# A change to a kernel

A Trainium2 kernel in raw Bass. Each change is traced through the code before it is run; then its result is given, and at the end why.

## The inputs

From the reference program:

~~~python
kernel_name = 'mk_gnn_resnorm_d4_gnn_r32_a93b61'
~~~

The reference program's inputs, by name, type and shape:

~~~text
x: float32 [3125, 256]
src: int32 [50000]
dst: int32 [50000]
edge_attr_50: float32 [50000, 50]
edge_type_2: int32 [50000]
edge_weight: float32 [50000]
L1_gnn_query: float32 [64, 256]
L1_gnn_gate_w1: float32 [512, 256]
L1_gnn_gate_b1: float32 [256]
L1_gnn_gate_w2: float32 [256, 256]
L1_gnn_gate_b2: float32 [256]
L1_gnn_W1: float32 [2, 768, 512]
L1_gnn_q1: float32 [512, 4]
L1_gnn_k1: float32 [512, 4]
L1_gnn_b1: float32 [512]
L1_gnn_W2: float32 [2, 512, 512]
L1_gnn_q2: float32 [512, 4]
L1_gnn_k2: float32 [512, 4]
L1_gnn_b2: float32 [512]
L1_gnn_W3: float32 [2, 512, 128]
L1_gnn_q3: float32 [128, 1]
L1_gnn_k3: float32 [128, 1]
L1_gnn_b3: float32 [128]
L1_gnn_proj_w: float32 [128, 256]
L1_gnn_proj_b: float32 [256]
L2_gnn_aw_W: float32 [256, 256]
L2_gnn_aw_b: float32 [256]
L2_gnn_m1_W: float32 [50, 256]
L2_gnn_m1_b: float32 [256]
L2_gnn_m2_W: float32 [256, 256]
L2_gnn_m2_b: float32 [256]
L2_gnn_o1_W: float32 [256, 256]
L2_gnn_o1_b: float32 [256]
L2_gnn_o2_W: float32 [256, 256]
L2_gnn_o2_b: float32 [256]
L3_gnn_W: float32 [256, 256]
L3_gnn_b: float32 [256]
~~~

## The kernel

This version passes the check below. Parts that the changes do not touch are left out, as marked.

~~~python
from contextlib import ExitStack
import numpy as np
import concourse.bass as bass
from concourse import mybir
F32 = mybir.dt.float32
I32 = mybir.dt.int32
ALU = mybir.AluOpType
ACT = mybir.ActivationFunctionType
AX = mybir.AxisListType
N, E, D = 3125, 50000, 256
P = 125
NT, ET = N // P, E // P
EC = 100
NEC = ET // EC
K = 64
R = 2 * K
# ... lines 17 to 21 left out
NCOL = (STAGES + 2) * G
LV = 6
U = 16
HF = 4
Q4 = U // HF
STEPS = ET + NT - 1
KS = -(-STEPS // U) * U
NODE_SHIFT = 0.5 / P - 0.5
T = 12
NS = KS // T
# ... lines 32 to 37 left out
def host_constants():
# ... lines 39 to 48 left out
    part, heads = np.arange(H4), np.zeros((H4, 8 + T), np.float32)
# ... lines 50 to 54 left out
class Mem:
# ... lines 56 to 64 left out
    def sb(self, name, shape, dt=F32):
        return self.ctx.enter_context(self.nc.sbuf_tensor(f"{self.phase}_{name}_sb", shape, dt))
    def ps(self, name, shape=(128, 512)):
        return self.ctx.enter_context(self.nc.psum_tensor(f"{self.phase}_{name}_ps", list(shape), F32))
    def sem(self, name):
        self.sems.append(self.nc.alloc_semaphore(f"{self.phase}_{name}"))
        return self.sems[-1]
EP, EF = 125, 400
SUBS = 4
WIN = 8
NF = 4
BATCH, NBATCH = 25, 5
SPLIT = 13
def layer0_list(nc, mem, dr, col, turns):
# ... lines 79 to 82 left out
    sn, cs, one = (mem.sb(n, [EP, EF]) for n in ("sn", "cs", "one"))
# ... lines 84 to 87 left out
    offset, total, first = mem.sb("offset", [EP, 1]), mem.sb("total", [EP, 1]), mem.sb("first", [EP, 1])
# ... lines 89 to 105 left out
     packed, added, rho_made, rho_turned, rho_copied, stored) = (mem.sem(n) for n in (
         "landed", "angles", "sines", "ranked", "counted", "wins", "win_made", "plane_made", "turned", "copied",
         "dve_picked", "packed", "added", "rho_made", "rho_turned", "rho_copied", "stored"))
    vec = nc.vector
# ... lines 110 to 115 left out
    with nc.Block() as block:
# ... lines 117 to 126 left out
        def _(dve):
# ... lines 128 to 233 left out
            def gather(b):
                for h in range(2):
# ... lines 236 to 238 left out
                    _, starts = nc.values_load_multi_w_load_instructions(
                        window[0:1, first_row:first_row + n], engines=(mybir.EngineType.DVE,), min_val=0,
                        max_val=(NCOL - WIN) * NF)
                    flat = acc[:].rearrange("k c f -> k (c f)")
                    for r in range(n):
                        here = flat[:, bass.ds(starts[r], WIN * NF)]
# ... lines 245 to 319 left out
def layer0_turn(nc, mem, dr, col, turns, mt):
# ... lines 321 to 344 left out
    vec = nc.vector
# ... lines 346 to 350 left out
    with nc.Block() as block:
        @block.sync
        def _(sp):
# ... lines 354 to 357 left out
            def load(group, q):
                rows = dr["rho"].rearrange("c r -> (c r)")[bass.ds(group * (G * R), G * R)]
                sp.dma_start(rb[q][:].rearrange("p g r -> p (g r)"), rows.partition_broadcast(128)).then_inc(
                    (sems["rb_in0"], sems["rb_in1"])[q], 16)
# ... lines 362 to 575 left out
    k["part"] = mem.sb("k_part", [1, NS, T // HF], I32)
    k["etile"] = mem.sb("k_etile", [1, KS + U], I32)
# ... lines 578 to 584 left out
    k["first"] = mem.sb("k_first", [EC, NEC], I32)
# ... lines 586 to 588 left out
def edge_order(nc, mem, dr, keep):
# ... lines 590 to 600 left out
    cut, one = mem.sb("cut", shape), mem.sb("one", shape)
# ... lines 602 to 617 left out
    landed, floats, counted, placed = (mem.sem("o_" + n) for n in ("landed", "floats", "counted", "placed"))
    stored, back, turned, copied = (mem.sem("o_" + n) for n in ("stored", "back", "turned", "copied"))
    member, summed, taken, cosine = (mem.sem("o_" + n) for n in ("member", "summed", "taken", "cosine"))
    local, ends_made, dl_turned, dl_copied, masked, mask_out = (mem.sem("o_" + n) for n in (
        "local", "ends_made", "dl_turned", "dl_copied", "masked", "mask_out"))
    vec = nc.vector
    def tiles(name):
        return dr[name].rearrange("(c p l) -> p c l", p=EC, l=P)
    with nc.Block() as block:
# ... lines 627 to 649 left out
        def _(pool):
            pool.wait_ge(found, 1)
            for t in range(NT):
                nc.gpsimd.indirect_dma_start(
                    out=near_i[:, t, :], out_offset=None, in_=dr["dst"].rearrange("(e l) -> e l", l=P),
                    in_offset=bass.IndirectOffsetOnAxis(ap=tile_i[:, t:t + 1], axis=0)).then_inc(near_in, 16)
        @block.vector
        def _(dve):
# ... lines 658 to 663 left out
            vec.memset(keep["etile"][:], 0)
# ... lines 665 to 669 left out
            vec.tensor_copy(keep["first"][:], f["dst"][:, :, 0])
# ... lines 671 to 753 left out
                    vec.tensor_tensor(keep["part"][:], apart[:], ends_of[:, :, :, 0], ALU.max)
# ... lines 755 to 763 left out
                    vec.tensor_copy(keep["etile"][0:1, 0:KS], ps[0:1, :]).then_inc(taken, 1)
# ... lines 765 to 808 left out
            for n in range(-(-NS // 4)):
                dve.wait_ge(dl_turned, n + 1)
                count = min(4, NS - 4 * n)
# ... lines 812 to 838 left out
        def _(pe):
# ... lines 840 to 848 left out
            for n, src in enumerate((gapb, one, d1, row, f["src"], cut, eid)):
# ... lines 850 to 853 left out
                last.then_inc(summed, 1)
# ... lines 855 to 877 left out
def source_order(nc, mem, dr, keep, gate):
    src, tile, lane = mem.sb("src", [P, ET]), mem.sb("tile", [P, ET]), mem.sb("lane", [P, ET])
    hot, running = mem.sb("hot", [P, NT, ET]), mem.sb("running", [P, NT, ET])
    before, count, base = mem.sb("before", [P, NT]), mem.sb("count", [P, NT]), mem.sb("base", [P, NT])
    place, step = mem.sb("place", [P, ET]), mem.sb("step", [P, ET])
# ... lines 883 to 887 left out
    landed, blanked, cleared, counted, totals, spread, started, passed, listed = (mem.sem(n) for n in (
        "landed", "blanked", "cleared", "counted", "totals", "spread", "begun", "passed", "listed"))
# ... lines 890 to 892 left out
    vec, mm, pr = nc.vector, nc.tensor.matmul, gate["pr"]
    LOADS = PROJECTION_LOADS + 5
    with nc.Block() as block:
# ... lines 896 to 912 left out
        def _(pe):
            pe.wait_ge(landed, 32)
            pe.wait_ge(counted, 1)
            mm(ps_total[0:NT, 0:1], count[:], ones[:, 0:1], start=True, stop=True).then_inc(totals, 1)
# ... lines 917 to 1020 left out
def group_edges(nc, pool, dr, keep, tiles, sem):
    for t in tiles:
        nc.gpsimd.indirect_dma_start(
            out=dr["grouped"], out_offset=bass.IndirectOffsetOnAxis(ap=keep["place"][:, t:t + 1], axis=0),
            in_=keep["value"][:, t, :], in_offset=None).then_inc(sem, 16)
def put_queries(nc, qe, keep, t, qsb, sem):
    nc.gpsimd.indirect_dma_start(
        out=qe, out_offset=bass.IndirectOffsetOnAxis(ap=keep["q_row"][:, t:t + 1], axis=0),
        in_=qsb[:, t].rearrange("p r h -> p (r h)"), in_offset=None).then_inc(sem, 16)
def node_tiles(nc, keep, first, count):
    _, tiles = nc.values_load_multi_w_load_instructions(keep["nk"][0:1, bass.ds(first, count)], engines=(mybir.EngineType.DVE,),
                                                        min_val=0, max_val=NT - 1)
    return tiles
def part_tiles(nc, keep, s, engine):
    parts = T // HF
    _, values = nc.values_load_multi_w_load_instructions(
        keep["part"][:].rearrange("o s p -> o (s p)")[:, bass.ds(s * parts, parts)], engines=(engine,), min_val=0, max_val=NT)
    return values
def attention(nc, mem, dr, keep, agg, heads, width, layer):
    H, W = heads, width // heads
    F, HT, PART = H * (W + 1), heads * T, P * 2 * heads
# ... lines 1042 to 1046 left out
    gx = mem.sb("gx", [P, 3, T, F + H])
    qs = mem.sb("qs", [P, KS, H])
    first = mem.sb("first", [EC, NEC, 2, H])
# ... lines 1050 to 1055 left out
    sel = mem.sb("sel", [P, 1, T // HF, HF, P])
# ... lines 1057 to 1059 left out
    hot = mem.sb("hot", [H4, 8 + T])
# ... lines 1061 to 1074 left out
    (landed, held, first_in, edge_in, spread, q_summed, q_taken, blank, cleared) = (nm(n) for n in (
        "landed", "held", "first_in", "edge_in", "spread", "q_summed", "q_taken", "blank", "cleared"))
    cut_made, cut_out = nm("cut_made"), [nm(f"cut_out{p}") for p in range(T // HF)]
    x_in, m_in = [nm(f"x{q}") for q in range(3)], [nm(f"m{q}") for q in range(3)]
    (scored, score_turned, ends_made, ends_listed, carried, carry_turned, ready, exped, grown_made, weights_turned,
     weights_made, mask_used, parted, acted, summed, added) = (nm(n) for n in (
         "scored", "score_turned", "ends_made", "ends_listed", "carried", "carry_turned", "ready", "exped", "grown_made",
         "weights_turned", "weights_made", "mask_used", "parted", "acted", "summed", "added"))
    vec, mm = nc.vector, nc.tensor.matmul
    PARTS = T // HF
    with nc.Block() as block:
        @block.gpsimd
        def _(pool):
            for c in range(NEC):
                nc.gpsimd.indirect_dma_start(
                    out=first[:, c].rearrange("p r h -> p (r h)"), out_offset=None, in_=q_table,
                    in_offset=bass.IndirectOffsetOnAxis(ap=keep["first"][:, c:c + 1], axis=0)).then_inc(first_in, 16)
            for step in range(STEPS):
                q, j = step // T % 3, step % T
                if step >= 3 * T and step % HF == 0:
                    pool.wait_ge(summed, step - 2 * T + HF)
                nc.gpsimd.indirect_dma_start(
                    out=gx[:, q, j, :], out_offset=None, in_=table, in_offset=bass.IndirectOffsetOnAxis(
                        ap=keep["row_step"][:, step:step + 1], axis=0)).then_inc(x_in[q], 16)
        @block.sync
        def _(sp):
# ... lines 1101 to 1105 left out
            sp.dma_start(hot[:], dr["c_heads"]).then_inc(landed, 16)
# ... lines 1107 to 1111 left out
            def store_cuts(s):
                for p in range(PARTS):
                    sp.wait_ge(cut_made, s * PARTS + p + 1)
                    sp.dma_start(dr["hots"][:, bass.ds((s * T + p * HF) * P, HF * P)], cuts[:, p].rearrange("p j n -> p (j n)")).then_inc(
# ... lines 1116 to 1131 left out
        def _(act):
            def weights(s):
                act.wait_ge(ready, s + 1)
                nc.scalar.activation(wexp[:], dw[:], ACT.Exp).then_inc(exped, 1)
            def scale(s, q):
                act.wait_ge(weights_made, s + 1)
                for j in range(T):
                    for h in range(H - 1 if j < shared * HF else H):
                        here = gx[:, q, j, h * (W + 1):(h + 1) * (W + 1)]
# ... lines 1141 to 1158 left out
        def _(pe):
# ... lines 1160 to 1185 left out
            def sums(s, q, p, together):
                n = s * T + p * HF
                for j in range(HF):
                    if together:
                        b, flags = p, dict(start=(j == 0), stop=(j == HF - 1))
                        if j == 0:
                            pe.wait_ge(added, n + 1)
                    else:
                        b, flags = (p + j) % 3, dict(start=True, stop=True)
                        pe.wait_ge(added, n + (1 if j < 2 else HF + j - 1))
                    pe.wait_ge(acted, n + j + 1)
                    for half in range(banks):
                        at = p * HF + j
                        last = mm(psa[b][0:P, half, 0:BF], sel[:, 0, p, j, :], gx[:, q, at, half * BF:(half + 1) * BF],
                                  **flags)
                    last.then_inc(summed, 1)
                if not together:
                    pe.wait_ge(added, n + 2 * HF + 1)
            pe.nop().then_inc(summed, T)
# ... lines 1205 to 1242 left out
        def _(dve):
# ... lines 1244 to 1267 left out
            for n in range(HF + 1):
                dve.nop().then_inc(added, 1)
            dve.wait_ge(q_taken, H)
            def score(s, q, landings):
                missing = KS - STEPS if isinstance(s, int) and s == NS - 1 else 0
                dve.wait_ge(x_in[q], landings * (16 * T) - 16 * missing)
# ... lines 1274 to 1277 left out
            def spread_in_tiles(s, q, landings):
                dve.wait_ge(m_in[q], landings * 16)
# ... lines 1280 to 1284 left out
                vec.tensor_tensor(lhs[:], hot[0:HT, 0:H].unsqueeze(1).broadcast_to([HT, 2, H]),
                                  both[:, P - 1:P + 1].unsqueeze(2).broadcast_to([HT, 2, H]), ALU.mult).then_inc(ends_made, 1)
            def spread_over_tiles(s):
                here = bass.ds(s * T, T)
# ... lines 1289 to 1297 left out
                vec.tensor_tensor(wide[:], carry[:].unsqueeze(2).broadcast_to([H, 2, H, T]),
                                  ident[0:H, 0:H].unsqueeze(1).unsqueeze(3).broadcast_to([H, 2, H, T]), ALU.mult).then_inc(
                                      carried, 1)
            def shift(s, q):
# ... lines 1302 to 1310 left out
                dve.nop().then_inc(ready, 1)
# ... lines 1312 to 1321 left out
            def hot_nodes(s, p):
                dve.wait_ge(summed, s * T + p * HF + HF)
# ... lines 1324 to 1326 left out
            def last_head(s, q, p, loads=False):
                tiles = None
                if p < shared:
                    here = gx[:, q, p * HF:p * HF + HF, (H - 1) * (W + 1):F]
# ... lines 1331 to 1342 left out
            def add(n, b, tile, steps):
                dve.wait_ge(summed, n + steps + T)
                here = agg[:, bass.ds(tile, 1), 0:F].rearrange("p o (b f) -> p (o b) f", b=banks)
                vec.tensor_tensor(here, psa[b][0:P, :, 0:BF], here, ALU.add).then_inc(added, steps)
                dve.drain()
            def grow_and_add(n, tile, steps):
                dve.wait_ge(summed, n + steps + T)
                here = agg[:, bass.ds(tile, 1), 0:F].rearrange("p o f -> p (o f)")
# ... lines 1351 to 1354 left out
                last.then_inc(added, steps)
# ... lines 1356 to 1370 left out
            def block_of(s, i, q, ahead):
                nxt, later = (q + 1) % 3, (q + 2) % 3
# ... lines 1373 to 1415 left out
    vec = nc.vector
# ... lines 1417 to 1426 left out
    vec = nc.vector
# ... lines 1428 to 1458 left out
def table_row(pr, xsb, r):
    H, W = pr["heads"], pr["width"] // pr["heads"]
# ... lines 1461 to 1464 left out
def nodes_gate(nc, mem, dr, keep, mt, gate):
    LAST, GN, RING = len(GROUPS) - 1, 4, 3
# ... lines 1467 to 1485 left out
    vec, mm = nc.vector, nc.tensor.matmul
    HALVES = [(g, GROUPS[g][a:a + 2]) for g in range(LAST + 1) for a in range(0, len(GROUPS[g]), 2)]
# ... lines 1488 to 1492 left out
    with nc.Block() as block:
# ... lines 1494 to 1640 left out
        def _(act):
# ... lines 1642 to 1647 left out
            def hidden(g):
                n = len(GROUPS[g]) * P
                act.wait_ge(gh_made, g + 1)
                for o in range(2):
                    last = nc.scalar.activation(ght[:, o, 0:n], psg[:, o, 0:n], ACT.Relu, bias=gc[:, o:o + 1])
                last.then_inc(ght_made, 1)
# ... lines 1654 to 1674 left out
        def _(dve):
            def residual(k):
# ... lines 1677 to 1679 left out
                here = slice(some.start, some.stop)
                vec.tensor_tensor(xn[:, here], psy[0:P, 0:len(some), :], xn[:, here], ALU.add).then_inc(y_taken, 1)
# ... lines 1682 to 1740 left out
def nodes_attend(nc, mem, dr, keep, agg, bias, names, width, heads, first):
    F, H = width, heads
    FW, RING, RAW, AHEAD = F + H, 3, 4, 3
# ... lines 1744 to 1758 left out
    vec, mm = nc.vector, nc.tensor.matmul
    xw = (dr["xw"] if H == 4 else dr["xw1"]).rearrange("(r n) c -> n r c", r=2)
    SCATTERS, BEFORE = (3, 6 * NT) if first else (2, 9 * NT)
    with nc.Block() as block:
        @block.sync
        def _(sp):
            sp.dma_start(bb[:], dr[bias].partition_broadcast(P)).then_inc(bias_in, 16)
            sp.dma_start(ident[:], dr["c_ident"]).then_inc(ident_in, 16)
            def load_kept(t):
                if t >= RAW:
                    sp.wait_ge(kept_used, t - RAW + 1)
                sp.dma_start(kept[:, t % RAW, :], rows(dr["h1"], t)).then_inc(kept_in[t % RAW], 16)
# ... lines 1771 to 1833 left out
        def _(act):
            def take_turned(t):
# ... lines 1836 to 1838 left out
                nc.scalar.activation(ht[:, t % 2].rearrange("p b n -> p (b n)"), pst[t % 2][:, 0:4 * P],
                                     ACT.Relu if first else ACT.Copy).then_inc(ht_made, 1)
# ... lines 1841 to 1850 left out
            def keep_rows(t):
                if first:
                    act.wait_ge(raw_made, t + 1)
                    act.dma_start(rows(dr["h1"], t), raw[:, t % RAW, :]).then_inc(kept_out[t % RAW], 16)
            def fold_kept(t):
                if not first and t < NT:
# ... lines 1857 to 1869 left out
            if first:
# ... lines 1871 to 1873 left out
        def _(dve):
            def attend(t):
                here = agg[:, t, 0:4 * 129].rearrange("p (h c) -> p h c", c=129)
                if t >= RAW:
                    dve.wait_ge(turned, t - RAW + 1)
                    if first:
                        dve.wait_ge(kept_out[t % RAW], 16 * (t // RAW))
                for h in range(4):
                    last = vec.scalar_tensor_tensor(raw[:, t % RAW, 128 * h:128 * h + 128], here[:, h, 0:128], den[:, t, h:h + 1],
                                                    bb[:, 128 * h:128 * h + 128], ALU.mult, ALU.add)
                if first:
# ... lines 1885 to 1905 left out
            vec.tensor_scalar(den[:], agg[:, 0:NT, 0:4 * 129].rearrange("p t (h c) -> p t h c", c=129)[:, :, :, 128], 1e-16, None,
# ... lines 1907 to 1922 left out
def nodes_mix(nc, mem, dr, keep, agg):
    LAST, GN = len(GROUPS) - 1, 4
# ... lines 1925 to 1940 left out
    x_in, grouped = mem.sem("x_in"), mem.sem("grouped")
    h2_out = [mem.sem(f"h2_out{q}") for q in range(2)]
    vec, mm = nc.vector, nc.tensor.matmul
# ... lines 1944 to 1947 left out
    with nc.Block() as block:
        @block.sync
        def _(sp):
# ... lines 1951 to 1956 left out
            for g in range(LAST + 1):
                if g:
                    sp.wait_ge(x_in, 32 * g)
                sp.dma_start(xa[:, tiles(g)], by_node("x0", g)).then_inc(x_in, 16)
                sp.dma_start(xb[:, tiles(g)], by_node("x1", g)).then_inc(x_in, 16)
            for g in range(LAST + 1):
# ... lines 1963 to 1965 left out
                sp.dma_start(by_node("h2", g), hsb[:, g % 2, 0:len(GROUPS[g])]).then_inc(h2_out[g % 2], 16)
# ... lines 1967 to 1970 left out
        def _(pool):
            nc.gpsimd.memset(power[:], -0.5).then_inc(powered, 1)
            pool.wait_ge(powered, 1)
            def root(out, x, g, made, done):
                n = len(GROUPS[g])
                pool.wait_ge(made, g + 1)
# ... lines 1977 to 2063 left out
        def _(dve):
            vec.memset(idle[:], 1.0)
            vec.tensor_scalar(den[:], agg[:, 0:NT, 128], 1e-16, None, ALU.add)
# ... lines 2067 to 2071 left out
            def attend(g):
                if g >= 2:
                    dve.wait_ge(turned, g - 1)
                for j, t in enumerate(GROUPS[g]):
                    last = vec.scalar_tensor_tensor(raw[:, g % 2, j, :], agg[:, t, 0:128], den[:, t:t + 1], b3[:], ALU.mult,
                                                    ALU.add)
                last.then_inc(raw_made, 1)
            def outer_bias(g):
                dve.wait_ge(x_in, 32 * (g + 1))
                vec.tensor_tensor(xa[:, tiles(g)], xa[:, tiles(g)], pb[:].unsqueeze(1).broadcast_to([P, len(GROUPS[g]), D]), ALU.add)
            def take_table(g):
# ... lines 2083 to 2086 left out
                vec.tensor_tensor(hsb[:, g % 2, 0:n], psh[0:P, 0:n, :], ab[:].unsqueeze(1).broadcast_to([P, n, D]), ALU.add).then_inc(
# ... lines 2088 to 2104 left out
                    vec.bn_stats(stats[:, t, :], xb[:, t, :])
                dve.drain()
                for t in GROUPS[g]:
                    vec.bn_aggr(mv[:, t, :], stats[:, t, :])
                dve.drain()
                vec.tensor_scalar(var[:, tiles(g)], mv[:, tiles(g), 1], 1e-5, None, ALU.add).then_inc(var_made, 1)
            def scale(g):
                dve.wait_ge(rsd_made, g + 1)
                for t in GROUPS[g]:
                    last = vec.tensor_scalar(xa[:, t, :], xb[:, t, :], mv[:, t, 0:1], rsd[:, t:t + 1], ALU.subtract, ALU.mult)
                last.then_inc(x2_made, 1)
            attend(0)
            attend(1)
            outer_bias(0)
            dve.drain()
            for g in range(LAST + 2):
                if g <= LAST:
                    squares(g)
                if g:
                    scale(g - 1)
                if g <= LAST:
                    residual(g)
                if g + 1 < LAST:
                    attend(g + 2)
                if g < LAST:
                    outer_bias(g + 1)
# ... lines 2131 to 2229 stand in the diff
                for x, lg, _ in parts:
                    nc.scalar.activation(lg[:], x, ACT.Abs)
                act.drain()
                for x, lg, _ in parts:
                    nc.scalar.activation(lg[:], lg[:], ACT.Exp, scale=-1.0)
                act.drain()
                for x, lg, made in parts[::-1]:
# ... lines 2237 to 2305 stand in the diff
    stats, mv = mem.sb("stats", [P, NT, 6]), mem.sb("mv", [P, NT, 2])
    w1, w2, w3 = (mem.sb(n, [128, 2, D]) for n in ("w1", "w2", "w3"))
    b1, half = mem.sb("b1", [128, 2]), mem.sb("half", [128, 1])
    b2, b3 = mem.sb("b2", [P, D]), mem.sb("b3", [P, D])
    ident = mem.sb("ident", [128, 128])
    at, lg, f1, h1 = (mem.sb(n, [128, 2, GN * P]) for n in ("at", "lg", "f1", "h1"))
    x3t, hs = mem.sb("x3t", [128, 2, GN * P]), mem.sb("hs", [P, 2, GN, D + 1])
    xr = mem.sb("xr", [P, NT, D])
    psa, psf = mem.ps("a", [128, 2, 512]), mem.ps("f", [128, 2, 512])
    pso, psh = mem.ps("o", [128, GN, D]), mem.ps("h", [128, GN, D])
    (landed, powered, blank, turned, at_made, hid, log_made, f1_made, h1_made, o_made, o_taken, var_made, rsd_made, x3_made,
     x3_turned, x3t_made, table, h3_made, x3_out, x_in) = (mem.sem(n) for n in (
         "landed", "powered", "blank", "turned", "at_made", "hid", "log_made", "f1_made", "h1_made", "o_made", "o_taken",
         "var_made", "rsd_made", "x3_made", "x3_turned", "x3t_made", "table", "h3_made", "x3_out", "x_in"))
    grouped = mem.sem("grouped")
    h3_out = [mem.sem(f"h3_out{q}") for q in range(2)]
    vec, mm = nc.vector, nc.tensor.matmul
    def tiles(g):
        return slice(GROUPS[g].start, GROUPS[g].stop)
    def by_node(name, g):
        return dr[name].rearrange("(t p) c -> p t c", p=P)[:, tiles(g)]
    with nc.Block() as block:
        @block.sync
        def _(sp):
            with nc.allow_non_contiguous_dma(reason="a short vector"):
# ... lines 2331 to 2336 left out
            for g in range(LAST + 1):
                if g:
                    sp.wait_ge(x_in, 16 * g)
                sp.dma_start(xr[:, tiles(g)], by_node("x2", g)).then_inc(x_in, 16)
# ... lines 2341 to 2360 left out
        def _(pe):
            def turn(g):
# ... lines 2363 to 2366 left out
                for j, t in enumerate(GROUPS[g]):
                    for b in range(2):
                        last = nc.tensor.transpose(psa[:, b, j * P:j * P + P], agg[:, t, 128 * b:128 * b + 128], ident[0:P, 0:P])
                last.then_inc(turned, 1)
            def hidden(g):
                n = len(GROUPS[g]) * P
                pe.wait_ge(at_made, g + 1)
                if g:
                    pe.wait_ge(f1_made, g)
                for o in range(2):
                    for b in range(2):
                        last = mm(psf[:, o, 0:n], w1[:, b, 128 * o:128 * o + 128], at[:, b, 0:n], start=(b == 0), stop=(b == 1))
                last.then_inc(hid, 1)
            def outer(g):
                pe.wait_ge(h1_made, g + 1)
                if g:
                    pe.wait_ge(o_taken, g)
                for j in range(len(GROUPS[g])):
                    for b in range(2):
                        last = mm(pso[0:P, j, :], h1[:, b, j * P:j * P + P], w2[:, b, :], start=(b == 0), stop=(b == 1))
# ... lines 2387 to 2407 left out
            hidden(0)
            turn(1)
            for g in range(LAST + 2):
                if g < LAST:
                    hidden(g + 1)
# ... lines 2413 to 2420 left out
        def _(act):
# ... lines 2422 to 2424 left out
            def take_turned(g):
                n = len(GROUPS[g]) * P
                act.wait_ge(turned, g + 1)
                if g:
                    act.wait_ge(hid, g)
                nc.scalar.copy(at[:, :, 0:n], psa[:, :, 0:n]).then_inc(at_made, 1)
            def log(g):
                n = len(GROUPS[g]) * P
                act.wait_ge(f1_made, g + 1)
                nc.scalar.activation(lg[:, :, 0:n], f1[:, :, 0:n], ACT.Abs)
                act.drain()
                nc.scalar.activation(lg[:, :, 0:n], lg[:, :, 0:n], ACT.Exp, scale=-1.0)
                act.drain()
                nc.scalar.activation(lg[:, :, 0:n], lg[:, :, 0:n], ACT.Ln, scale=0.5, bias=half[:]).then_inc(log_made, 1)
# ... lines 2439 to 2445 left out
            log(0)
            take_turned(1)
            for g in range(LAST + 2):
                if g < LAST:
                    log(g + 1)
# ... lines 2451 to 2455 left out
        def _(dve):
# ... lines 2457 to 2461 left out
            def bias(g):
                n = len(GROUPS[g]) * P
                dve.wait_ge(hid, g + 1)
# ... lines 2465 to 2468 left out
            def soft(g):
# ... lines 2470 to 2473 left out
                vec.scalar_tensor_tensor(h1[:, :, 0:n], f1[:, :, 0:n], 0.0, lg[:, :, 0:n], ALU.max, ALU.add).then_inc(h1_made, 1)
                dve.drain()
            def residual(g):
                n = len(GROUPS[g])
                dve.wait_ge(o_made, g + 1)
                dve.wait_ge(x_in, 16 * (g + 1))
# ... lines 2480 to 2493 left out
            def outer_bias(g):
                dve.wait_ge(x_in, 16 * (g + 1))
                vec.tensor_tensor(xr[:, tiles(g)], xr[:, tiles(g)], b2[:].unsqueeze(1).broadcast_to([P, len(GROUPS[g]), D]), ALU.add)
            def take_table(g):
# ... lines 2498 to 2501 left out
                vec.tensor_tensor(hs[:, g % 2, 0:n, 0:D], psh[0:P, 0:n, :], b3[:].unsqueeze(1).broadcast_to([P, n, D]), ALU.add).then_inc(
# ... lines 2503 to 2517 left out
def source_mean(nc, mem, dr, keep, agg):
    W, RING = D + 1, 4
    HALVES = STEPS // HF
    TURNS, LEFT = divmod(HALVES, RING)
    gx = mem.sb("gx", [P, RING, HF, W])
    grouped = mem.sb("grouped", [P, KS, 2], I32)
    lane, sel = mem.sb("lane", [P, KS]), mem.sb("sel", [P, 2, HF, P])
# ... lines 2525 to 2529 left out
    listed, landed, x3_in, sel_made, summed, added, var_made, root_made, made, done = (mem.sem(n) for n in (
        "listed", "landed", "x3_in", "sel_made", "summed", "added", "var_made", "root_made", "made", "done"))
    x_in = [mem.sem(f"x{q}") for q in range(RING)]
    vec = nc.vector
# ... lines 2534 to 2536 left out
    with nc.Block() as block:
        @block.sync
        def _(sp):
# ... lines 2540 to 2543 left out
            for g in range(NT // GROUP):
                sp.wait_ge(made, g + 1)
# ... lines 2546 to 2549 left out
        def _(pool):
            pool.wait_ge(listed, 16)
            for step in range(STEPS):
                h, j = step // HF, step % HF
                if h >= RING and j == 0:
                    pool.wait_ge(summed, (h - RING + 2) * HF)
                nc.gpsimd.indirect_dma_start(
                    out=gx[:, h % RING, j, :], out_offset=None, in_=dr["h3"], in_offset=bass.IndirectOffsetOnAxis(
                        ap=grouped[:, step, 0:1], axis=0)).then_inc(x_in[h % RING], 16)
        @block.tensor
        def _(pe):
            pe.nop().then_inc(summed, HF)
            def sums(h, i, q):
                pe.wait_ge(sel_made, h + 1)
                pe.wait_ge(added, h + 1)
                pe.wait_ge(x_in[q], i * (16 * HF) + 16 * HF)
                for j in range(HF):
                    nc.tensor.matmul(pss[q % 2][0:P, j, 0:W], sel[:, q % 2, j, :], gx[:, q, j, :], start=True,
                                     stop=True).then_inc(summed, 1)
            with pe.Fori(0, TURNS) as i:
                for q in range(RING):
                    sums(i * RING + q, i, q)
            for q in range(LEFT):
                sums(TURNS * RING + q, TURNS, q)
# ... lines 2574 to 2578 left out
        def _(dve):
            def pick(h, q):
                vec.tensor_tensor(sel[:, q % 2], iota[0:P, 0:P].unsqueeze(1).broadcast_to([P, HF, P]),
                                  lane[:, bass.ds(h * HF, HF)].unsqueeze(2).broadcast_to([P, HF, P]),
                                  ALU.is_equal).then_inc(sel_made, 1)
            def add(h, q):
                _, tiles = nc.values_load_multi_w_load_instructions(
                    keep["bucket"][0:1, bass.ds(h * HF, HF)], engines=(mybir.EngineType.DVE,), min_val=0, max_val=NT - 1)
                for j in range(HF):
                    dve.wait_ge(summed, h * HF + (HF + j + 1))
                    here = agg[:, bass.ds(tiles[j], 1), 0:W].rearrange("p o f -> p (o f)")
                    vec.tensor_tensor(here, pss[q % 2][0:P, j, 0:W], here, ALU.add)
                    dve.drain()
                dve.nop().then_inc(added, 1)
            for t in range(0, NT + 1, 13):
                vec.memset(agg[:, t:t + 13, 0:W], 0.0)
            dve.nop().then_inc(added, 2)
# ... lines 2596 to 2601 left out
            with dve.Fori(0, TURNS - 1) as i:
# ... lines 2603 to 2605 left out
            for h in range((TURNS - 1) * RING, HALVES):
# ... lines 2607 to 2609 left out
            vec.tensor_scalar(inv[:], agg[:, 0:NT, D], 1.0, None, ALU.max)
# ... lines 2611 to 2614 left out
            for t in range(NT):
                vec.scalar_tensor_tensor(x3[:, t, :], agg[:, t, 0:D], inv[:, t:t + 1], x3[:, t, :], ALU.mult, ALU.add)
# ... lines 2617 to 2627 left out
            for t in range(NT):
                last = vec.tensor_scalar(res[:, t, :], x3[:, t, :], mv[:, t, 0:1], root[:, t:t + 1], ALU.subtract, ALU.mult)
                if t % GROUP == GROUP - 1:
                    last.then_inc(made, 1)
def build(nc, dr):
# ... lines 2633 to 2636 left out
        dr[name] = nc.dram_tensor("scratch_" + name, shape, F32, kind="Internal").ap()
    dr["hots"] = nc.dram_tensor("scratch_hots", (P, KS * P), F32, kind="Internal").ap()
    dr["grouped"] = nc.dram_tensor("scratch_grouped", (P * KS, 2), I32, kind="Internal").ap()
    def phase(name):
        return Mem(nc, name)
    with phase("keep") as keeper:
# ... lines 2643 to 2650 left out
        keep = edge_lists(keeper)
# ... lines 2652 to 2661 left out
        agg = keeper.sb("agg", [P, NT + 1, 516])
# ... lines 2663 to 2696 left out
    dr = {n: nc.dram_tensor("in_" + n, a.shape, mybir.dt.from_np(a.dtype), kind="ExternalInput").ap()
          for n, a in arrays.items()}
# ... lines 2699 to 2702 left out
~~~

## The check

Each version is built for the chip and then run in the instruction-level simulator with its race detector on. The run must end, and the outputs must be finite and agree with the reference within bounds. A version can fail by a data race, a semaphore race, a deadlock, NaN or inf, wrong values, a read of memory that it has not written, or a refusal by the build. The simulator fills memory that was never written with NaN and refuses most reads of bytes that still belong to an earlier tile.

## Change 1, to the kernel above

~~~diff
--- before.py
+++ after.py
@@ -2131,99 +2131,122 @@
                     dve.drain()
                 if g:
                     take_table(g - 1)
+def quad_tiles(nc, keep, first, count, engine):
+    _, values = nc.values_load_multi_w_load_instructions(
+        keep["part"][:].rearrange("o s p -> o (s p)")[:, bass.ds(first, count)], engines=(engine,), min_val=0, max_val=NT,
+        skip_runtime_bounds_check_because="parts are made on chip as tile numbers below NT, or NT")
+    return values
 def filter_sum(nc, mem, dr, keep, agg):
     C4 = HF * P
-    gx = mem.sb("gx", [P, 2, HF, D])
+    LAP = 4
+    QUADS = STEPS // HF
+    LOOPS = (QUADS - 6) // LAP
+    gx = mem.sb("gx", [P, LAP, HF, D])
     ea = mem.sb("ea", [64, 2, HF, P])
     m1, m2, mb = mem.sb("m1", [64, D]), mem.sb("m2", [128, 2, D]), mem.sb("mb", [P, D])
     half = mem.sb("half", [128, 1])
     lg1, h1 = ([mem.sb(f"{n}{q}", [128, 2, C4]) for q in range(2)] for n in ("lg1", "h1"))
-    f2, lg2 = ([mem.sb(f"{n}{q}", [P, HF, D]) for q in range(2)] for n in ("f2", "lg2"))
-    ms = mem.sb("ms", [P, HF, D])
+    f2, lg2, ms = ([mem.sb(f"{n}{q}", [P, HF, D]) for q in range(2)] for n in ("f2", "lg2", "ms"))
     sel = mem.sb("sel", [P, 2, HF, P])
     ps1, ps2, ps3 = [mem.ps(f"1{q}", [128, 2, 512]) for q in range(2)], mem.ps("2", [128, HF, D]), mem.ps("3", [128, HF, D])
-    (landed, used, ea_free, hid, log1_made, h1_made, filt, f2_made, log2_made, ms_made,
+    (landed, ea_free, hid, log1_made, h1_made, filt, f2_made, log2_made, ms_made,
      summed, added) = (mem.sem(n) for n in (
-         "landed", "used", "ea_free", "hid", "log1_made", "h1_made", "filt",
-         "f2_made", "log2_made", "ms_made", "summed", "added"))
-    x_in, e_in, hot_in = ([mem.sem(f"{n}{q}") for q in range(2)] for n in ("x", "e", "hot"))
+         "landed", "ea_free", "hid", "log1_made", "h1_made", "filt", "f2_made", "log2_made", "ms_made",
+         "summed", "added"))
+    x_in = [mem.sem(f"x{q}") for q in range(LAP)]
+    e_in, hot_in = ([mem.sem(f"{n}{q}") for q in range(2)] for n in ("e", "hot"))
     vec, mm = nc.vector, nc.tensor.matmul
-    TURNS, U2 = STEPS // (2 * HF), 2 * HF
+    def runs(i, r):
+        return not isinstance(i, int) or 0 <= LAP * i + r < QUADS
+    def later(i, r, first):
+        return not isinstance(i, int) or LAP * i + r >= first
+    def laps(engine, lap):
+        lap(-1, LAP)
+        with engine.Fori(0, LOOPS) as i:
+            lap(i, LAP)
+        for i in range(LOOPS, -(-QUADS // LAP)):
+            lap(i, min(LAP, QUADS - i * LAP))
     with nc.Block() as block:
         @block.gpsimd
         def _(pool):
-            pool.wait_ge(landed, 16 * 4)
             for step in range(STEPS):
-                j, q = step % HF, step // HF % 2
-                if j == 0:
-                    pool.wait_ge(used, step // HF + 1)
+                j, n = step % HF, step // HF
+                if j == 0 and n >= LAP:
+                    pool.wait_ge(ms_made, n - LAP + 1)
                 nc.gpsimd.indirect_dma_start(
-                    out=gx[:, q, j, :], out_offset=None, in_=dr["h2"], in_offset=bass.IndirectOffsetOnAxis(
-                        ap=keep["src_step"][:, step:step + 1], axis=0)).then_inc(x_in[q], 16)
+                    out=gx[:, n % LAP, j, :], out_offset=None, in_=dr["h2"], in_offset=bass.IndirectOffsetOnAxis(
+                        ap=keep["src_step"][:, step:step + 1], axis=0)).then_inc(x_in[n % LAP], 16)
         @block.sync
         def _(sp):
             sp.dma_start(m1[0:50, :], dr["L2_gnn_m1_W"]).then_inc(landed, 16)
             sp.dma_start(m1[50:51, :], dr["L2_gnn_m1_b"].rearrange("(o c) -> o c", o=1)).then_inc(landed, 16)
             sp.dma_start(m2[:], dr["L2_gnn_m2_W"].rearrange("(b p) o -> p b o", p=128)).then_inc(landed, 16)
             sp.dma_start(mb[:], dr["L2_gnn_m2_b"].partition_broadcast(P)).then_inc(landed, 16)
-            def load(first, q):
-                for j in range(HF):
-                    tile = sp.value_load(keep["etile"][0:1, bass.ds(first + j, 1)], min_val=0, max_val=ET - 1)
-                    sp.dma_start(ea[0:50, q, j, :], dr["ea_t"][:, bass.ds(tile * P, P)]).then_inc(e_in[q], 16)
-            def load_hots(n, q):
-                sp.dma_start(sel[:, q].rearrange("p j n -> p (j n)"), dr["hots"][:, bass.ds(n * (HF * P), HF * P)]).then_inc(
-                    hot_in[q], 16)
+            def load(i, r):
+                if runs(i, r):
+                    if later(i, r, 2):
+                        sp.wait_ge(hid, i * LAP + r - 1)
+                    for j in range(HF):
+                        tile = sp.value_load(keep["etile"][0:1, bass.ds((i * LAP + r) * HF + j, 1)], min_val=0, max_val=ET - 1)
+                        sp.dma_start(ea[0:50, r % 2, j, :], dr["ea_t"][:, bass.ds(tile * P, P)]).then_inc(e_in[r % 2], 16)
+            def load_hots(i, r):
+                if runs(i, r):
+                    if later(i, r, 2):
+                        sp.wait_ge(summed, i * LAP + r - 1)
+                    sp.dma_start(sel[:, r % 2].rearrange("p j n -> p (j n)"), dr["hots"][:, bass.ds((i * LAP + r) * (HF * P), HF * P)]).then_inc(
+                        hot_in[r % 2], 16)
+            def lap(i, count):
+                for r in range(count):
+                    load(i, r + 5)
+                    load_hots(i, r + 2)
             sp.wait_ge(ea_free, 1)
-            for n in range(5):
-                if n >= 2:
-                    sp.wait_ge(hid, n - 1)
-                load(n * HF, n % 2)
-                if n < 2:
-                    load_hots(n, n)
-            with sp.Fori(0, TURNS - 1) as i:
-                for q in range(2):
-                    sp.wait_ge(hid, 2 * i + q + 4)
-                    load(i * U2 + (q + 5) * HF, 1 - q)
-                    sp.wait_ge(summed, 2 * i + q + 1)
-                    load_hots(2 * i + q + 2, q)
+            load(-1, 4)
+            laps(sp, lap)
             for q in range(2):
-                sp.wait_ge(e_in[q], 16 * HF * (TURNS + 2 - q))
-                sp.wait_ge(hot_in[q], 16 * TURNS)
+                sp.wait_ge(e_in[q], 16 * HF * (QUADS // 2))
+                sp.wait_ge(hot_in[q], 16 * (QUADS // 2))
         @block.tensor
         def _(pe):
-            def hidden(n, q, landings):
-                pe.wait_ge(e_in[q], landings)
-                if not isinstance(n, int) or n > 1:
-                    pe.wait_ge(h1_made, n - 1)
-                for o in range(2):
-                    last = mm(ps1[q][:, o, 0:C4], m1[0:51, 128 * o:128 * o + 128],
-                              ea[0:51, q].rearrange("p j e -> p (j e)"), start=True, stop=True)
-                last.then_inc(hid, 1)
-            def filters(n, q):
-                pe.wait_ge(h1_made, n + 1)
-                if not isinstance(n, int) or n:
-                    pe.wait_ge(f2_made, n)
-                for j in range(HF):
-                    for b in range(2):
-                        last = mm(ps2[0:P, j, :], h1[q][:, b, j * P:j * P + P], m2[:, b, :], start=(b == 0), stop=(b == 1))
-                last.then_inc(filt, 1)
+            def hidden(i, r):
+                if runs(i, r):
+                    pe.wait_ge(e_in[r % 2], i * (LAP // 2 * 16 * HF) + (r // 2 + 1) * (16 * HF))
+                    if later(i, r, 2):
+                        pe.wait_ge(h1_made, i * LAP + r - 1)
+                    for o in range(2):
+                        last = mm(ps1[r % 2][:, o, 0:C4], m1[0:51, 128 * o:128 * o + 128],
+                                  ea[0:51, r % 2].rearrange("p j e -> p (j e)"), start=True, stop=True)
+                    last.then_inc(hid, 1)
+            def filters(i, r):
+                if runs(i, r):
+                    pe.wait_ge(h1_made, i * LAP + r + 1)
+                    if later(i, r, 1):
+                        pe.wait_ge(f2_made, i * LAP + r)
+                    for j in range(HF):
+                        for b in range(2):
+                            last = mm(ps2[0:P, j, :], h1[r % 2][:, b, j * P:j * P + P], m2[:, b, :], start=(b == 0), stop=(b == 1))
+                    last.then_inc(filt, 1)
+            def sums(i, r, tile):
+                pe.wait_ge(ms_made, i * LAP + r + 1)
+                pe.wait_ge(added, i * LAP + r + 1)
+                pe.wait_ge(hot_in[r % 2], i * (LAP // 2 * 16) + (r // 2 + 1) * 16)
+                with pe.If(tile < NT):
+                    for j in range(HF):
+                        last = mm(ps3[0:P, 0, :], sel[:, r % 2, j, :], ms[r % 2][:, j, :], start=(j == 0), stop=(j == HF - 1))
+                    last.then_inc(summed, 1)
+                with pe.If(tile > NT - 1):
+                    for j in range(HF):
+                        last = mm(ps3[0:P, j, :], sel[:, r % 2, j, :], ms[r % 2][:, j, :], start=True, stop=True)
+                    last.then_inc(summed, 1)
+            def lap(i, count):
+                if runs(i, 0):
+                    tiles = quad_tiles(nc, keep, i * LAP, count, mybir.EngineType.PE)
+                for r in range(count):
+                    hidden(i, r + 4)
+                    if runs(i, r):
+                        sums(i, r, tiles[r])
+                    filters(i, r + 3)
             pe.wait_ge(landed, 16 * 4)
-            hidden(0, 0, 16 * HF)
-            hidden(1, 1, 16 * HF)
-            filters(0, 0)
-            hidden(2, 0, 32 * HF)
-            filters(1, 1)
-            with pe.Fori(0, TURNS) as i:
-                for q in range(2):
-                    n = 2 * i + q
-                    hidden(n + 3, 1 - q, (i + 2 + q) * (16 * HF))
-                    filters(n + 2, q)
-                    pe.wait_ge(ms_made, n + 1)
-                    pe.wait_ge(added, n + 1)
-                    pe.wait_ge(hot_in[q], i * 16 + 16)
-                    for j in range(HF):
-                        last = mm(ps3[0:P, j, :], sel[:, q, j, :], ms[:, j, :], start=True, stop=True)
-                    last.then_inc(summed, 1)
+            laps(pe, lap)
         @block.scalar
         def _(act):
             def log(parts):
@@ -2237,69 +2260,74 @@
                     nc.scalar.activation(lg[:], lg[:], ACT.Ln, scale=0.5, bias=half[0:lg.shape[0], :]).then_inc(made, 1)
             hidden = [(ps1[q][:, :, 0:C4], lg1[q], log1_made) for q in range(2)]
             filters = [(f2[q][:], lg2[q], log2_made) for q in range(2)]
+            def lap(i, count):
+                for r in range(count):
+                    parts = []
+                    if runs(i, r + 1):
+                        act.wait_ge(f2_made, i * LAP + r + 2)
+                        parts.append(filters[(r + 1) % 2])
+                    if runs(i, r + 3):
+                        act.wait_ge(hid, i * LAP + r + 4)
+                        parts.append(hidden[(r + 3) % 2])
+                    log(parts)
             nc.scalar.preload_act_table_set("natural_log_exp_and_others")
             act.wait_ge(ea_free, 1)
-            act.wait_ge(hid, 1)
-            log([hidden[0]])
-            act.wait_ge(hid, 2)
-            log([hidden[1]])
-            act.wait_ge(h1_made, 1)
-            act.wait_ge(hid, 3)
-            act.wait_ge(f2_made, 1)
-            log([filters[0], hidden[0]])
-            with act.Fori(0, TURNS) as i:
-                for q in range(2):
-                    n = 2 * i + q
-                    act.wait_ge(h1_made, n + 2)
-                    act.wait_ge(hid, n + 4)
-                    act.wait_ge(f2_made, n + 2)
-                    log([filters[1 - q], hidden[1 - q]])
+            laps(act, lap)
         @block.vector
         def _(dve):
-            def make_h1(n, q):
-                dve.wait_ge(log1_made, n + 1)
-                if not isinstance(n, int) or n >= 2:
-                    dve.wait_ge(filt, n - 1)
-                vec.scalar_tensor_tensor(h1[q][:], ps1[q][:, :, 0:C4], 0.0, lg1[q][:], ALU.max, ALU.add).then_inc(h1_made, 1)
-            def make_f2(n, q):
-                dve.wait_ge(filt, n + 1)
-                vec.tensor_tensor(f2[q][:], ps2[0:P], mb[:].unsqueeze(1).broadcast_to([P, HF, D]), ALU.add).then_inc(
-                    f2_made, 1)
+            def make_h1(i, r):
+                if runs(i, r):
+                    dve.wait_ge(log1_made, i * LAP + r + 1)
+                    if later(i, r, 2):
+                        dve.wait_ge(filt, i * LAP + r - 1)
+                    vec.scalar_tensor_tensor(h1[r % 2][:], ps1[r % 2][:, :, 0:C4], 0.0, lg1[r % 2][:], ALU.max, ALU.add).then_inc(
+                        h1_made, 1)
+            def make_f2(i, r):
+                if runs(i, r):
+                    dve.wait_ge(filt, i * LAP + r + 1)
+                    vec.tensor_tensor(f2[r % 2][:], ps2[0:P], mb[:].unsqueeze(1).broadcast_to([P, HF, D]), ALU.add).then_inc(
+                        f2_made, 1)
+            def products(i, r):
+                if runs(i, r):
+                    dve.wait_ge(log2_made, i * LAP + r + 1)
+                    vec.scalar_tensor_tensor(f2[r % 2][:], f2[r % 2][:], 0.0, lg2[r % 2][:], ALU.max, ALU.add)
+                    dve.drain()
+                    dve.wait_ge(x_in[r % LAP], i * (16 * HF) + (r // LAP + 1) * (16 * HF))
+                    vec.tensor_tensor(ms[r % 2][:], f2[r % 2][:], gx[:, r % LAP], ALU.mult).then_inc(ms_made, 1)
+            def add(i, r, tile):
+                def one(to, j):
+                    here = agg[:, bass.ds(to, 1), 0:D].rearrange("p o f -> p (o f)")
+                    last = vec.tensor_tensor(here, ps3[0:P, j, :], here, ALU.add)
+                    dve.drain()
+                    return last
+                dve.wait_ge(summed, i * LAP + r + 1)
+                with dve.If(tile < NT):
+                    one(tile, 0)
+                with dve.If(tile > NT - 1):
+                    tiles = node_tiles(nc, keep, (i * LAP + r) * HF, HF)
+                    for j in range(HF):
+                        one(tiles[j], j)
+                dve.nop().then_inc(added, 1)
+            def lap(i, count):
+                for r in range(count):
+                    make_f2(i, r + 2)
+                    make_h1(i, r + 3)
+                    if r == 0 and runs(i, 0):
+                        tiles = quad_tiles(nc, keep, i * LAP, count, mybir.EngineType.DVE)
+                    products(i, r + 1)
+                    if runs(i, r):
+                        add(i, r, tiles[r])
             for q in range(2):
                 vec.memset(ea[:, q], 1.0)
             vec.memset(half[:], 0.5)
+            dve.drain()
+            dve.nop().then_inc(ea_free, 1)
             for t in range(0, NT + 1, 13):
                 vec.memset(agg[:, t:t + 13, 0:D], 0.0)
             dve.drain()
-            for sem in (ea_free, added, used, used):
-                dve.nop().then_inc(sem, 1)
+            dve.nop().then_inc(added, 1)
             dve.wait_ge(landed, 16 * 4)
-            make_h1(0, 0)
-            make_h1(1, 1)
-            make_f2(0, 0)
-            make_h1(2, 0)
-            make_f2(1, 1)
-            with dve.Fori(0, TURNS) as i:
-                for q in range(2):
-                    n = 2 * i + q
-                    dve.wait_ge(log2_made, n + 1)
-                    vec.scalar_tensor_tensor(f2[q][:], f2[q][:], 0.0, lg2[q][:], ALU.max, ALU.add)
-                    tiles = node_tiles(nc, keep, i * U2 + q * HF, HF // 2)
-                    dve.drain()
-                    dve.wait_ge(x_in[q], (i + 1) * (16 * HF))
-                    vec.tensor_tensor(ms[:], f2[q][:], gx[:, q], ALU.mult)
-                    tiles += node_tiles(nc, keep, i * U2 + q * HF + HF // 2, HF // 2)
-                    dve.drain()
-                    dve.nop().then_inc(ms_made, 1)
-                    dve.nop().then_inc(used, 1)
-                    make_h1(n + 3, 1 - q)
-                    make_f2(n + 2, q)
-                    dve.wait_ge(summed, n + 1)
-                    for j in range(HF):
-                        here = agg[:, bass.ds(tiles[j], 1), 0:D].rearrange("p o f -> p (o f)")
-                        vec.tensor_tensor(here, ps3[0:P, j, :], here, ALU.add)
-                        dve.drain()
-                    dve.nop().then_inc(added, 1)
+            laps(dve, lap)
 def nodes_filter(nc, mem, dr, keep, agg):
     LAST, GN = len(GROUPS) - 1, 4
     var, rsd, power = mem.sb("var", [P, NT]), mem.sb("rsd", [P, NT]), mem.sb("power", [P, GN])
~~~

### Trace

1. Hunks in order.
 - A new `quad_tiles` loads tile numbers from `keep["part"]` into registers of one engine, with a keyword that skips the runtime bounds check.
 - `gx` goes from 2 to `LAP` = 4 slots. `ms` becomes two buffers. `used` goes, and `x_in` becomes four semaphores.
 - `runs`, `later` and `laps` replace the per-engine prologues and loops.
 - Pool: drops the `landed` wait, and waits on `ms_made` instead of `used`.
 - SP: `load` and `load_hots` carry their own waits, and the closing counts change.
 - PE: `hidden` and `filters` use (i, r). `sums` has two `pe.If` branches on `ps3`.
 - ACT: `lap` builds `parts`, without its `h1_made` waits.
 - DVE: `products` and `add` are new, with `dve.If`. The start-up increments are reordered.

2. Constants. NT = 25, ET = 400, STEPS = 424, HF = 4, QUADS = 106, KS = 432, NS = 36, LOOPS = (106-6)//4 = 25. `laps` runs lap(-1, 4), then i = 0..24, then i = 25 with min(4, 6) = 4 and i = 26 with min(4, 2) = 2. The current quad is n = 4i + r. Inside the Fori `runs` is always true, so the largest quads matter: i = 24, r = 3 gives load 104, hidden 103, filters 102, h1 102, f2 101. All are below 106.

3. Does the tail cover every quad exactly once?
 - SP starts with `load(-1, 4)` = quad 0. lap(-1) loads 1..4 and hots 0, 1. The loop loads 5..104 and hots 2..101. i = 25 loads 105 and hots 102..105.
 - PE: lap(-1) does hidden 0..3 and filters 0..2. The loop does hidden 4..103, filters 3..102 and sums 0..99. i = 25 does hidden 104, 105, filters 103..105 and sums 100..103. i = 26 does sums 104, 105.
 - ACT: lap(-1) logs hidden 0..2 and filter 0. i = 25 ends hidden at 105 and filters at 104. i = 26 does filter 105, then `log([])`, which only drains.
 - DVE: lap(-1) does f2 0, 1, h1 0..2 and product 0. i = 25 ends f2 and h1 at 105 and product at 104. i = 26 does product 105 and adds 104, 105.
 Nothing is missing or doubled.

4. DMA counts. `hidden` waits `e_in[r % 2]` at 128i + 64(r//2 + 1). Quad 0 as (-1, 4): -128 + 192 = 64. Quad 5 as (0, 5): 192, the third landing on slot 1. `products` waits `x_in[r % 4]` at 64i + 64(r//4 + 1): quad 0 gives -64 + 128 = 64, and quad 4 as (0, 4) gives 128. `hot_in`: quad 105 as (26, 1) gives 26*32 + 16 = 848 = 16*53, equal to SP's closing count. SP's other close is 64*53 = 3392 for each parity. The Trainium skill says that only the full 16 of a DMA means its data landed; these waits need every DMA of the quad.

5. Can a later DMA's increments fill an earlier wait? `load` of n waits `hid` >= n-1, so hidden(n-2) has passed its wait and finished reading the slot. `load_hots` of n waits `summed` >= n-1, so sums(n-2) is done. Pool's quad n waits `ms_made` >= n-3, so products(n-4) is complete. Each slot's semaphore is reused only after its consumer. Closed.

6. Does Pool need the removed `landed` wait? That semaphore counts the four weight loads only. `gx` is written first by the gathers, `keep["src_step"]` and `dr["h2"]` belong to earlier blocks, and `landed` itself was produced inside this block. No bytes lose their producer.

7. ACT dropped `h1_made`. Quad n's log overwrites `lg1[n % 2]`, read by make_h1(n-2). ACT waits `hid` >= n+1, and hidden(n) waited `h1_made` >= n-1, which means make_h1(n-2) completed. For `lg2[m % 2]`, ACT waits `f2_made` >= m+1. make_f2(m) comes on DVE after products(m-2), whose read of `lg2` is followed by `dve.drain()`. Ordered.

8. `ms`: products(n+1) writes slot (n+1) % 2, read by sums(n-1). add(n-1) ran before it and waited `summed` >= n. Good. Removing the drain before the `ms_made` increment leaves `then_inc(ms_made, 1)` on the multiply itself, which fires on completion.

9. Same-engine hazards on DVE. make_f2(n+3) overwrites `f2` read by the multiply of products(n+1); add(n) with its drain lies between. At the first trip there is no add: product 0 in lap(-1), then make_f2(2) in the loop writes `f2[0]`. Is that write able to pass the read? The only hazard is write-after-read: the in-place write of `f2[0]` was drained. The Trainium skill makes the VectorE queue strict FIFO, and its caution is about a read after a write. The later write does not start ahead of the earlier input stream. RAW of make_f2 into `products` goes through `log2_made`. This closes on engine order, the thinnest closure here.

10. PSUM: `ps1` two tensors of 2 banks each, `ps2` 2, `ps3` 2, total 8. Same-tile branch: four matmuls into `ps3[0:P, 0, :]`, start at j = 0, stop at j = 3, with no other group between in that bank. Other branch: each column block is one start/stop matmul, so clearing the bank's bits destroys no data. sums(n) waits `added` >= n+1: one preset plus add(n-1), whose nop follows a drain. `add` waits `summed` >= n+1, incremented once because tile < NT and tile > NT-1 are complementary. hidden(n) on `ps1` waits make_h1(n-2); filters(n) on `ps2` waits make_f2(n-1). h1's reuse: make_h1(n) waits `filt` >= n-1. No bank is met by two engines.

11. Deadlock, step n in the steady state.
 - PE's hidden(n+4) needs load(n+4), which needs hidden(n+2), and needs make_h1(n+2), DVE step n-1.
 - That needs ACT step n-1: `hid` >= n+3 from PE step n-2, and f2 of quad n from DVE step n-2.
 - sums(n) needs products(n) and add(n-1), both DVE step n-1; add(n-1) needs PE step n-1.
 - hots(n) is issued at SP step n-2, after load(n+3), needing `hid` >= n+2, and waits `summed` >= n-1.
 - filters(n+3) needs h1(n+3), DVE step n, and f2(n+2), both fed by filters(n+2) and ACT step n; hidden(n+4) precedes them.
 Every need lies earlier. Start: hidden(0) and hidden(1) need no `h1_made`; filters(0) needs h1(0), which needs only log 0. No cycle.

12. Values. `keep["part"]` is [1, 36, 3] = 108 entries and indices reach 105. It is made by `ALU.max` of `apart` and the first tile's number, a tile or NT, as `part_tiles` bounds it. The lines making `apart` are left out. Tile NT is never added to, because of the If; `agg` has 26 tiles anyway. PE and DVE load the same number. Summing four steps of one tile in PSUM equals four separate adds up to rounding.

13. Start-up order: `ea` and `half` memsets, drain, `ea_free`; SP and ACT wait on it. `agg` memsets, drain, `added`. `mb` is read after `landed`. Each is covered.

14. Space: gx 16384, ea 4000, m1 1024, m2 2048, mb 1024, half 4, lg1 and h1 16000, f2, lg2 and ms 24576, sel 4000: 69060 bytes, a growth of 12 KiB. `agg` is 26*516*4 = 53664. Attention's `gx` alone is 3*12*520*4 = 74880 beside the same `agg`, so this phase is not the tight one.

15. Forecast. The riskiest new access is DVE's write of `ms[r % 2]` against PE's sums(n-2), closed by `dve.wait_ge(summed, i * LAP + r + 1)` in the preceding add. What remains open is the write-after-read at the first trip, closed by queue order, and the builder's handling of `pe.If`, PE register loads and the new keyword, on which no printed line shows a fault. A pass is forecast.

Verdict before the run: it passes the check (chance of passing: 80 in 100).

### Result

The version failed with a data race.

~~~text
RaceCondition: Single-core race (core 0)
WRITE(filter_f20_sb) without proper synchronization with prior op READ(filter_f20_sb) which is DVE instruction #5565, but this WRITE is only synchronized with DVE instructions through #5564.
Prior Instruction I-35079 : DVE TensorTensor wait:S[filter_x0]>=64 out=[dt.float32@filter_ms0_sb_set:[[1024, 125], [1, 1024]]] in=[dt.float32@filter_f20_sb_set:[[1024, 125], [1, 1024]], dt.float32@filter_gx_sb_set:[[4096, 125], [1, 1024]]] op=AluOpType.mult  update:S[filter_ms_made]++1
Current Instruction I-35090 : DVE TensorTensor wait:S[filter_filt]>=R[DVE_tmp_35087] out=[dt.float32@filter_f20_sb_set:[[1024, 125], [1, 1024]]] in=[dt.float32@filter_2_ps_set:[[1024, 125], [1, 1024]], dt.float32@filter_mb_sb_set:[[256, 125], [0, 4], [1, 256]]] op=AluOpType.add  update:S[filter_f2_made]++1
~~~

## Trying a fix

Step 9 found this pair: I-35079, instruction #5565, is products(0)'s multiply reading `f2[0]`; I-35090 is make_f2(2) writing it, synchronized only through #5564. Queue order does not close it. The repair supplies a drain wherever `lap` skips `add`, since later laps drain inside `add`.

~~~diff
--- before.py
+++ after.py
@@ -2318,4 +2318,6 @@
                     if runs(i, r):
                         add(i, r, tiles[r])
+                    else:
+                        dve.drain()
             for q in range(2):
                 vec.memset(ea[:, q], 1.0)
~~~

The drain after products(0) completes its read of `f2[0]` before make_f2(2) starts. It runs four times, only in lap(-1), where `runs(i, r)` is false; all later rounds drain in `add` between the multiply and the next write of that buffer. No count, wait or byte of space changes, and a drain waits on no other engine. The remaining risk is a fault hidden further on, in the conditional branches or the part numbers, which the failed run may not have reached. Chance of passing: 83 in 100.

The patched version passed the check.

The pass confirms that a drain between the multiply of quad 0 and `make_f2` of quad 2 is the order that the check missed; the patched version was not run on a chip. It cures the fault that the message reports. Of the four drains in `lap(-1, LAP)` only the one at r = 3 has a product to order; the other three are spare. A drain after the multiply in `products` would serve too.

## Why change 1 failed

The rule is the message's: under this check, queue order alone does not order a DVE write after an earlier DVE read of the same bytes. Between them must stand a drain, or a wait for a count that is reached only once the read has completed. Before the change, the loop had `dve.drain()` after its multiply and before the next `make_f2`; the change removed it.

Chip harm is unclear. The Trainium skill's PSUM page calls the queue strict FIFO; its VectorE page describes a flush between operations, yet says an operation that is not held starts earlier. Its measured stale cases are reads after writes, not this write after a read.

The trace in hindsight. Step 9 went wrong. It found the very pair and closed it with "The later write does not start ahead of the earlier input stream." That was assumed: strict FIFO orders issue, and the trace named nothing that made the multiply's read complete first.

The printed code pointed the other way. The old loop drained between `vec.tensor_tensor(ms[:], f2[q][:], gx[:, q], ALU.mult)` and the next `make_f2`, and the new code kept an equivalent only inside `add`, which `if runs(i, r)` skips for quad -1. The patched version restores it on that path.

Step 8 passed over the removed drain by looking only at the increment on `ms_made`, not at what else the drain ordered. Step 15 carried the same open point and still forecast a pass. The counts of steps 2 to 4 and the 69060 bytes of step 14 recount correctly.

To carry over. When a change removes a DVE drain and leaves the order to a drain in a conditional helper, run the trip where the helper is skipped. Under this check, do not close a DVE write after a DVE read on queue order alone.
